# A change to a kernel

A Trainium2 kernel in raw Bass. Each change is traced through the code before it is run; then its result is given, and at the end why.

## The inputs

From the reference program:

~~~python
kernel_name = 'mk_conv_preact_d2_conv_nchw1024_r2_dc38d5'
_drawn_inputs = setup_inputs
def setup_inputs(seed: int=0):
    np.random.seed(seed)
    _w = jnp.asarray
    def _rec_inputs():
        import jax
        import jax.numpy as jnp
        _gk = jax.random.key(seed)
        x = -0.000125 + 0.9999 * jax.random.normal(jax.random.fold_in(_gk, 1), (8, 512, 32, 32), jnp.float32)
        return x
    x = _rec_inputs()
    def _L0_conv_setup():
        import jax, jax.numpy as jnp
        import numpy as np
        CS = 5
        PAD = CS // 2
        EPS = 1e-12
        key = jax.random.key(seed)
        k1, k2, k3 = jax.random.split(key, 3)
        B, C, H, W = (8, 512, 32, 32)
        OC, INC = (512, C + CS * CS)
        feature = jax.random.normal(k1, (B, C, H, W), dtype=jnp.float32)
        conv_w = jax.random.normal(k2, (OC, INC), dtype=jnp.float32) * 0.02
        conv_b = jax.random.normal(k3, (OC,), dtype=jnp.float32) * 0.02
        return {'feature': feature, 'conv_w': conv_w, 'conv_b': conv_b}
    _L0_conv_all = _L0_conv_setup()
    _L0_conv_in = {k: v for k, v in _L0_conv_all.items() if k in ('conv_w', 'conv_b')}
    del _L0_conv_all
    def _L1_conv_setup():
        import jax, jax.numpy as jnp
        import numpy as np
        K = 5
        PAD = K // 2
        EPS = 1e-12
        key = jax.random.key(seed)
        k1, k2, k3 = jax.random.split(key, 3)
        b, c, h, w = (8, 512, 32, 32)
        out_ch = 512
        feature = jax.random.normal(k1, (b, c, h, w), dtype=jnp.float32)
        conv_w = jax.random.normal(k2, (out_ch, c + K * K), dtype=jnp.float32) * 0.02
        conv_b = jax.random.normal(k3, (out_ch,), dtype=jnp.float32) * 0.02
        return {'feature': feature, 'conv_w': conv_w, 'conv_b': conv_b}
    _L1_conv_all = _L1_conv_setup()
    _L1_conv_in = {k: v for k, v in _L1_conv_all.items() if k in ('conv_w', 'conv_b')}
    del _L1_conv_all
    return {'x': x, 'L0_conv_conv_w': _L0_conv_in['conv_w'], 'L0_conv_conv_b': _L0_conv_in['conv_b'], 'L1_conv_conv_w': _L1_conv_in['conv_w'], 'L1_conv_conv_b': _L1_conv_in['conv_b']}
def setup_inputs(seed=0):
    import zlib
    import numpy as np
    out = dict(_drawn_inputs(seed))
    spreads = {}
    factors = {'L0_conv_conv_b': 4.569, 'L1_conv_conv_b': 4.788}
    for name, (base, spread) in spreads.items():
        noise = np.random.default_rng([zlib.crc32(name.encode()), seed]).standard_normal(out[name].shape)
        drawn = base * np.exp(spread * noise) if base else spread * noise
        out[name] = jnp.asarray(drawn.astype(out[name].dtype))
    for name, factor in factors.items():
        out[name] = (out[name] * factor).astype(out[name].dtype)
    return out
~~~

## The kernel

This version passes the check below. Parts that the changes do not touch are left out, as marked.

~~~python
from contextlib import ExitStack
import concourse.bass as bass
from concourse import mybir
ALU = mybir.AluOpType
ACT = mybir.ActivationFunctionType
AX = mybir.AxisListType
F32 = mybir.dt.float32
F16 = mybir.dt.float16
I32 = mybir.dt.int32
P = 128
HALF = 512
BATCHES, LAYERS = 8, 2
UNITS = BATCHES * LAYERS
LEAD = 2
RING = 4
V_SCALE = 256.0
W_SCALE = 1024.0
def unit_layer(u):
    if u <= LEAD:
        return 0
    return 1 if u % 2 or u > UNITS - LEAD - 2 else 0
def unit_batch(u):
    if u <= LEAD:
        return u
    if unit_layer(u) == 0:
        return (u + LEAD) // 2
    return (u - LEAD - 1) // 2 if u < UNITS - LEAD else u - BATCHES
ORDER = [(unit_layer(u), unit_batch(u)) for u in range(UNITS)]
assert sorted(ORDER) == [(l, b) for l in range(LAYERS) for b in range(BATCHES)]
def build(nc, x, w0, b0, w1, b1, out):
    B, C, HI, WI = x.shape
    PIX = HI * WI
    KT = C // P
    CI = w0.shape[1]
    S = 5
    R = S // 2
    NS = S * S
    GROUP = C // 32
    ROWS = P // WI
    BLOCKS = PIX // P
    BAND = (ROWS + 2 * R) * WI
    PAIRS = BLOCKS // 2
    REACH = 2 * R * WI + S
    CENTRE = R * WI + R
    SPAN = HALF // WI
    PW = WI + 2 * R
    PSZ = PW * (HI + 2 * R)
    BACK = 64
    NROWS = BACK + NS + 1
    MIR = (HI - 1) * PW + WI
    GPAD = 64
    GSZ = GPAD + BLOCKS * P * BAND + GPAD
    GROUPS = 2 * KT
    BN = 6
# ... lines 55 to 57 left out
    x_v = x.rearrange("b (t p) h w -> b p t (h w)", p=P)
    out_v = out.rearrange("b (t p) h w -> b p t (h w)", p=P)
    ctx = ExitStack()
    with ctx:
        def sb(name, shape, dt):
            return ctx.enter_context(nc.sbuf_tensor(name, shape, dt))
        def ps(name, shape, dt):
            return ctx.enter_context(nc.psum_tensor(name, shape, dt))
        def sem(name):
            return ctx.enter_context(nc.semaphore(name))
        band_dram = nc.dram_tensor("band_dram", (2, GSZ), F32)
        rows_dram = nc.dram_tensor("rows_dram", (2, (NS + 1) * PSZ), F32)
        xs = sb("xs", [P, RING, KT, PIX], F32)
        opnd = sb("opnd", [P, RING, 2, KT, PIX], F16)
        wh = sb("wh", [P, LAYERS, KT, C], F16)
        whh = sb("whh", [P, LAYERS, KT, C], F16)
        wl = sb("wl", [P, LAYERS, KT, C], F16)
        wvol = sb("wvol", [P, LAYERS, C], F16)
        vol = sb("vol", [P, PIX], F16)
        v2 = sb("v2", [P, 2, PIX], F32)
        band = sb("band", [P, PAIRS, HALF], F32)
        skew = sb("skew", [P, BLOCKS, REACH], F32)
        nbr = sb("nbr", [P, BLOCKS, NROWS], F32)
        rows = sb("rows", [NROWS, PSZ], F32)
        mirror = sb("mirror", [NS, HI * PW], F32)
        rn_far = sb("rn_far", [NS, HI * PW], F32)
        rn_own = sb("rn_own", [NS, HI * PW], F32)
        corr = sb("corr", [NS, PIX], F32)
        act_out = sb("act_out", [P, 2, HALF], F32)
        ident = sb("ident", [P, P], F32)
        avg = sb("avg", [P, P], F32)
# ... lines 89 to 103 left out
        wup = sb("wup", [P, LAYERS, KT], F32)
        wdown = sb("wdown", [P, LAYERS, KT], F32)
        bias = sb("bias", [P, LAYERS, KT], F32)
        w_raw = [opnd[:, RING - LAYERS + l, :, :, :].rearrange("p a t n -> p (a t n)").bitcast(F32)
                 [:, 0:KT * CI].rearrange("p (t n) -> p t n", t=KT) for l in range(LAYERS)]
        conv_ps = ps("conv_ps", [P, 4, HALF], F32)
        gram_ps = ps("gram_ps", [P, 2, HALF], F32)
        turn_ps = ps("turn_ps", [P, 2, HALF], F32)
        const_step = sem("const_step")
        pads_out = sem("pads_out")
        w_in = [sem(f"w_in{l}") for l in range(LAYERS)]
        x_in = [[sem(f"x_in{q}_{t}") for t in range(KT)] for q in range(2)]
        x_out = [sem(f"x_out{t}") for t in range(KT)]
        w_step = sem("w_step")
        w_scaled = sem("w_scaled")
        w_turned = sem("w_turned")
        w_high = sem("w_high")
        w_half = sem("w_half")
        w_low = sem("w_low")
# ... lines 123 to 130 left out
        band_sb = sem("band_sb")
# ... lines 132 to 140 left out
        corr_step = sem("corr_step")
        vol_high = sem("vol_high")
        vol_low = sem("vol_low")
        conv = sem("conv")
        relu = sem("relu")
        x_sum = sem("x_sum")
        CONSTS = 11
        BN_STEPS = KT + KT + 2
        GN_STEPS = 11
        RN_STEPS = 8
        CORR_STEPS = 3
        W_STEPS = 5
        W_HIGHS = KT + 2
        W_LOWS = KT + 1
        def wait(eng, s, value):
            if not isinstance(value, int) or value > 0:
                eng.wait_ge(s, value)
        def ring_slot(b):
            return b % RING
        def slots(eng, step):
            for k in range(-1, UNITS + 1):
                step(k, k, 0)
        def valid(u):
            return 0 <= u < UNITS
        def w_turned_at(l, n):
            return conv_ps[:, n, :] if l == 0 and n < KT else gram_ps[:, n % 2, :]
        FIRST_AT = lambda k0: 0 if k0 == 1 else 2
        V2_ON_POOL = (0, 1)
        AFFINE_AT = lambda k0: 0 if k0 > 1 else FIRST_AT(k0)
        NORM_AT = lambda k0: {0: 4, 1: 1}.get(k0, 2)
        TURN_AT = lambda k0: 5 if k0 == 0 else 4
        HOLD = 1
        W_AT = 3
        block = ctx.enter_context(nc.Block())
        @block.sync
        def _(sp):
            def load(b, slot, q):
                for t in range(KT):
                    sp.dma_start(xs[:, slot, t, :], x_v[b, :, t, :]).then_inc(x_in[q][t], 16)
            def load_weights(l):
                sp.dma_start(w_raw[l], weights[l].rearrange("(t p) c -> p t c", p=P)).then_inc(w_in[l], 16)
                with nc.allow_non_contiguous_dma(reason="512 bias values, once"):
                    sp.dma_start(bias[:, l, :], biases[l].rearrange("(t p) -> p t", p=P)).then_inc(w_in[l], 16)
            load(0, 0, 0)
            load(1, 1, 1)
            for l in range(LAYERS):
                load_weights(l)
            sp.wait_ge(const_step, CONSTS)
            for q in range(2):
                sp.dma_start(band_dram[q:q + 1, 0:GPAD], rows[0:1, 0:GPAD]).then_inc(pads_out, 16)
                sp.dma_start(band_dram[q:q + 1, GSZ - GPAD:GSZ], rows[0:1, 0:GPAD]).then_inc(pads_out, 16)
            sp.wait_ge(pads_out, 64)
            sp.wait_ge(bn_step, BN_STEPS)
            load(2, 2, 0)
            def tile_out(k, k0, i, t):
                b = unit_batch(k0 - 1) + 2 * i
                sp.wait_ge(x_sum, GROUPS * (k - 1) + 2 * t + 2)
                sp.dma_start(out_v[b, :, t, :], xs[:, ring_slot(b), t, :]).then_inc(x_out[t], 16)
            def tile_in(k, k0, i, t):
                b_0 = unit_batch(k0 - 1)
                b = b_0 + 2 * i
                if b_0 + RING < BATCHES:
                    sp.wait_ge(x_out[t], 16 * (b + 1))
                    sp.dma_start(xs[:, ring_slot(b), t, :], x_v[b + RING, :, t, :]).then_inc(x_in[b_0 % 2][t], 16)
            def band_through_dram(k, q):
                for p in range(PAIRS):
                    sp.wait_ge(band_sb, PAIRS * k + p + 1)
                    dst = bass.AP(band_dram, q * GSZ + GPAD + 2 * p * P * BAND,
                                  [[BAND, P], [P * BAND, 2], [1, BAND]])
                    sp.dma_start(dst, band[:, p, :].rearrange("p (a n) -> p a n", a=2)).then_inc(band_out, 16)
                sp.wait_ge(band_out, 16 * PAIRS * (k + 1))
                src = bass.AP(band_dram, q * GSZ + GPAD - R, [[BAND + 1, P], [P * BAND, BLOCKS], [1, REACH]])
                sp.dma_start(skew[:, :, :], src).then_inc(skew_in, 16)
# ... lines 214 to 217 left out
                             rows[BACK:NROWS, :]).then_inc(rows_out, 16)
            def views_from_dram(k, q):
                sp.wait_ge(rows_out, 16 * (k + 1))
                base = q * (NS + 1) * PSZ
                sp.dma_start(mirror[:, 0:MIR],
                             bass.AP(rows_dram, base, [[S * PSZ + 1, S], [PSZ + PW, S], [1, MIR]])
                             ).then_inc(mirror_in, 16)
# ... lines 225 to 228 left out
                             bass.AP(rows_dram, base + NS * PSZ + R * PW + R, [[0, NS], [1, MIR]])
                             ).then_inc(mirror_in, 16)
            def step(k, k0, i):
                finished = valid(k0 - 1) and unit_layer(k0 - 1) == 1
                if valid(k0):
                    band_through_dram(k, k0 % 2)
                if k0 == 0:
                    sp.wait_ge(bn_step, 2 * BN_STEPS)
                    load(3, 3, 1)
                if finished:
                    tile_out(k, k0, i, 0)
                    tile_in(k, k0, i, 0)
                    tile_out(k, k0, i, 1)
                if valid(k0):
                    rows_to_dram(k, k0 % 2)
                if finished:
                    tile_in(k, k0, i, 1)
                if valid(k0):
                    views_from_dram(k, k0 % 2)
                if finished:
                    for t in range(2, KT):
                        tile_out(k, k0, i, t)
                    for t in range(2, KT):
                        tile_in(k, k0, i, t)
            slots(sp, step)
            for t in range(KT):
                sp.wait_ge(x_out[t], 16 * BATCHES)
        @block.gpsimd
        def _(pool):
# ... lines 258 to 270 left out
            pool.memset(rows[:, :], 0.0).then_inc(const_step, 1)
            pool.memset(band[:, 0, 0:R * WI], 0.0).then_inc(const_step, 1)
            pool.memset(band[:, PAIRS - 1, HALF - R * WI:HALF], 0.0).then_inc(const_step, 1)
            pool.memset(vol[:, :], 0.0).then_inc(const_step, 1)
            pool.memset(wvol[:, :, :], 0.0).then_inc(const_step, 1)
            pool.memset(nbr[:, :, NS:BACK], 0.0).then_inc(const_step, 1)
            def scaled_weights(l):
                pool.wait_ge(w_step, W_STEPS * (l + 1))
                for m in range(KT):
                    last = pool.tensor_scalar(w_raw[l][:, m, :], w_raw[l][:, m, :], wup[:, l, m:m + 1], W_SCALE,
                                              ALU.mult, ALU.mult)
                last.then_inc(w_scaled, 1)
            def half_weights(l):
                for t in range(KT):
                    pool.wait_ge(w_high, W_HIGHS * l + t + 1)
                    pool.tensor_scalar(whh[:, l, t, :], wh[:, l, t, :], 0.5, 1.0, ALU.mult, ALU.mult
                                       ).then_inc(w_half, 1)
            def correlation(k):
                own = rows[0:NS, :].rearrange("s (h w) -> s h w", w=PW)[:, R:R + HI, R:R + WI]
                mir, far, near = (a[:, :].rearrange("s (h w) -> s h w", w=PW)[:, :, 0:WI]
                                  for a in (mirror, rn_far, rn_own))
                dst = corr[:, :].rearrange("s (h w) -> s h w", w=WI)
                pool.wait_ge(mirror_in, 48 * (k + 1))
                pool.wait_ge(rows_v, k + 1)
                pool.wait_ge(rows_a, k + 1)
                pool.tensor_tensor(mir, mir, near, ALU.mult).then_inc(corr_step, 1)
                wait(pool, vol_low, k)
                wait(pool, vol_high, 2 * k)
                pool.tensor_tensor(dst, own, far, ALU.mult).then_inc(corr_step, 1)
                pool.wait_ge(corr_step, CORR_STEPS * k + 2)
                pool.tensor_tensor(dst, dst, mir, ALU.add).then_inc(corr_step, 1)
            def double_tiles(u):
                pool.wait_ge(gn_step, GN_STEPS * (u + 1))
                for t in range(KT):
                    wait(pool, low, KT * u + t - 1)
                    pool.tensor_scalar(v2[:, t % 2, :], xs[:, ring_slot(unit_batch(u)), t, :],
                                       affine[:, 1, 0, t:t + 1], affine[:, 1, 1, t:t + 1], ALU.mult, ALU.add
                                       ).then_inc(twice, 1)
            def step(k, k0, i):
                if k0 == 0:
                    scaled_weights(0)
                if k0 + 1 in V2_ON_POOL:
                    double_tiles(k0 + 1)
                if k0 == 0:
                    half_weights(0)
                if valid(k0):
                    correlation(k)
                if k0 == 0:
                    scaled_weights(1)
                    half_weights(1)
            slots(pool, step)
        @block.tensor
        def _(pe):
# ... lines 324 to 329 left out
            def turn_weights(l, n):
                pe.wait_ge(w_scaled, l + 1)
                bank = w_turned_at(l, n)
                if l == 0 and n == KT:
                    pe.wait_ge(band_sb, PAIRS * 2)
                if l == 1:
                    pe.wait_ge(w_low, W_LOWS + max(n - 1, 0))
                for m in range(KT):
                    cols = slice(n * P, (n + 1) * P) if n < KT else slice(C, CI)
                    last = pe.transpose(bank[0:cols.stop - cols.start, m * P:(m + 1) * P],
                                        w_raw[l][:, m, cols], ident[:, :])
                last.then_inc(w_turned, 1)
            def channels(u, slot, l, g):
                m, n = g // 2, g % 2
                wait(pe, relu, GROUPS * u + g - 3)
                for t in range(KT):
                    for w, part in ((wh, 0), (wl, 0), (whh, 1)):
                        pe.matmul(conv_ps[:, g % 4, :], w[:, l, t, m * P:(m + 1) * P],
                                  opnd[:, slot, part, t, n * HALF:(n + 1) * HALF],
                                  start=(t == 0 and w is wh), stop=False)
            def volume(l, g):
                m, n = g // 2, g % 2
                pe.matmul(conv_ps[:, g % 4, :], wvol[0:96, l, m * P:(m + 1) * P],
                          vol[0:96, n * HALF:(n + 1) * HALF], start=False, stop=True).then_inc(conv, 1)
            def step(k, k0, i):
                if valid(k0):
                    slot = k0 % RING
                    pe.wait_ge(high, KT * (k + 1))
                    pe.wait_ge(low, KT * (k + 1))
                    if k0 == 2:
                        pe.wait_ge(w_low, W_LOWS * LAYERS)
                    for p in range(PAIRS):
                        wait(pe, band_sb, PAIRS * k + p - 1)
                        for j in range(2 * p, 2 * p + 2):
# ... lines 364 to 371 left out
                                                     start=(t == 0 and part == 0),
                                                     stop=(t == KT - 1 and part == 1))
                        last.then_inc(gram, 1)
                u0 = k0 - 1
                if valid(u0):
                    u = k - 1
                    l = unit_layer(u0)
                    slot = u0 % RING
                for g in range(GROUPS):
                    if valid(k0 + 1) and g == (1 if k0 == 1 else 2):
                        average(k + 1)
                    if k0 == 0 and g == 3:
                        for n in range(KT):
                            turn_weights(0, n)
                    if k0 == 1 and g == 1:
                        turn_weights(0, KT)
                    if k0 == 1 and g >= W_AT:
                        turn_weights(1, g - W_AT)
                    if valid(k0) and g == TURN_AT(k0):
                        pe.wait_ge(rn_step, RN_STEPS * (k + 1))
# ... lines 392 to 394 left out
                            last = pe.transpose(turn_ps[0:NROWS, j * P // HALF, j * P % HALF:j * P % HALF + P],
                                                nbr[:, j, :], ident[:, :])
                        last.then_inc(turned, 1)
                    if not valid(u0):
                        continue
                    if u0 in (0, LEAD + 1) and g == 0:
                        pe.wait_ge(w_half, KT * (l + 1))
                        pe.wait_ge(w_low, W_LOWS * l + KT)
                    channels(u, slot, l, g)
                    hold = 3 if u0 == UNITS - 1 else HOLD
                    if u0 in (0, LEAD + 1) and g == hold:
                        pe.wait_ge(w_low, W_LOWS * (l + 1))
                    if g == hold:
                        pe.wait_ge(vol_high, 2 * (u + 1))
                        pe.wait_ge(vol_low, u + 1)
                        for h in range(hold):
                            volume(l, h)
                    if g >= hold:
                        volume(l, g)
            slots(pe, step)
        @block.scalar
        def _(act):
            act.wait_ge(const_step, CONSTS)
            act.activation(carrier[:, 8:9], ident[:, 0:1], ACT.Sqrt)
            def high_weights(l, n):
                act.wait_ge(w_turned, (KT + 1) * l + n + 1)
                if n < KT:
                    act.activation(wh[:, l, n, :], w_turned_at(l, n), ACT.Copy).then_inc(w_high, 1)
                    return
                for at in (0, 32):
                    act.activation(wvol[at:at + NS, l, :], w_turned_at(l, n)[0:NS, :], ACT.Copy
                                   ).then_inc(w_high, 1)
            def norm_tile(u, u0, i, t):
                xt = xs[:, ring_slot(unit_batch(u0) + 2 * i), t, :]
                act.activation(opnd[:, u0 % RING, 0, t, :], xt, ACT.Identity, bias=affine[:, 0, 1, t:t + 1],
                               scale=affine[:, 0, 0, t:t + 1]).then_inc(high, 1)
            def volume_high(u):
                act.wait_ge(corr_step, CORR_STEPS * (u + 1))
                wait(act, conv, GROUPS * u)
                for at in (0, 64):
                    act.activation(vol[at:at + NS, :], corr[:, :], ACT.Copy, scale=V_SCALE / 2
                                   ).then_inc(vol_high, 1)
            def step(k, k0, i):
                u0, u = k0 - 1, k - 1
                for p in range(PAIRS):
                    if valid(k0):
                        act.wait_ge(gram, PAIRS * k + p + 1)
                        if p == 0:
                            wait(act, band_out, 16 * PAIRS * k)
                        a = R * WI if p == 0 else 0
                        z = HALF - (R * WI if p == PAIRS - 1 else 0)
                        act.activation(band[:, p, a:z], gram_ps[:, p % 2, a:z], ACT.Copy).then_inc(band_sb, 1)
                if valid(u0):
                    volume_high(u)
                if k0 == 1:
                    high_weights(0, KT)
                for g in range(GROUPS):
                    if k0 == 1 and g >= W_AT:
                        high_weights(1, g - W_AT)
                    if g == FIRST_AT(k0) and valid(k0 + 1):
                        act.wait_ge(gn_step, GN_STEPS * (k + 1) + 4)
# ... lines 456 to 460 left out
                    if 0 <= t < KT and valid(k0 + 1):
                        if t == 0:
                            act.wait_ge(gn_step, GN_STEPS * (k + 2))
                        if k0 in (1, 2):
                            act.wait_ge(w_turned, (KT + 1) * k0)
                        norm_tile(k + 1, k0 + 1, i, t)
                    if k0 == 0 and g == 7:
                        for n in range(KT):
                            high_weights(0, n)
                    if g == TURN_AT(k0) and valid(k0):
                        act.wait_ge(turned, k + 1)
# ... lines 472 to 485 left out
        def _(dve):
            dve.wait_ge(const_step, CONSTS)
            def carry_dve(at):
                dve.memset(carrier[:, at:at + 1], 0.0)
            def unit_stats(k, k0, i):
                u, u0 = k + 1, k0 + 1
                b_0 = unit_batch(u0)
                slot = ring_slot(b_0 + 2 * i)
                base = BN_STEPS * u
                if unit_layer(u0) == 1:
                    wait(dve, x_sum, GROUPS * (u - 2))
                    if not isinstance(u, int):
                        carry_dve(KT)
                for t in range(KT):
                    if unit_layer(u0) == 0:
                        dve.wait_ge(x_in[b_0 % 2][t], 16 * (b_0 // 2 + 1 + i))
                        if not isinstance(u, int):
                            carry_dve(t)
                    for h in range(2):
                        last = dve.bn_stats(stats[:, t, h, :], xs[:, slot, t, h * HALF:(h + 1) * HALF])
                    last.then_inc(bn_step, 1)
                if k0 >= 0:
                    dve.wait_ge(group_avg, u)
                wait(dve, bn_step, base + KT)
                if not isinstance(u, int):
                    carry_dve(KT + 1)
                for t in range(KT):
                    dve.bn_aggr(mv[:, t, :], stats[:, t, :, :].rearrange("p h s -> p (h s)")).then_inc(bn_step, 1)
                dve.wait_ge(bn_step, base + 2 * KT)
                dve.tensor_tensor(gtmp[:, :], mv[:, :, 0], mv[:, :, 0], ALU.mult).then_inc(bn_step, 1)
                dve.wait_ge(bn_step, base + 2 * KT + 1)
                dve.tensor_tensor(mv[:, :, 1], mv[:, :, 1], gtmp[:, :], ALU.add).then_inc(bn_step, 1)
                if valid(k0 - 1):
                    volume_low(k)
            def unit_affine(k, k0):
                u = k + 1
                base = GN_STEPS * u
# ... lines 523 to 548 left out
            def low_tile(k, k0, i, t):
                u, slot = k + 1, (k0 + 1) % RING
                dve.wait_ge(gn_step, GN_STEPS * (k + 2))
                if k0 + 1 not in V2_ON_POOL:
                    wait(dve, low, KT * u + t - 1)
                    dve.tensor_scalar(v2[:, t % 2, :], xs[:, ring_slot(unit_batch(k0 + 1) + 2 * i), t, :],
                                      affine[:, 1, 0, t:t + 1], affine[:, 1, 1, t:t + 1], ALU.mult, ALU.add
                                      ).then_inc(twice, 1)
                dve.wait_ge(high, KT * u + t + 1)
                dve.wait_ge(twice, KT * u + t + 1)
                dve.scalar_tensor_tensor(out=opnd[:, slot, 1, t, :], in0=opnd[:, slot, 0, t, :], scalar=-2.0,
                                         in1=v2[:, t % 2, :], op0=ALU.mult, op1=ALU.add).then_inc(low, 1)
            def volume_low(k):
                u = k - 1
                dve.wait_ge(vol_high, 2 * u + 1)
                dve.scalar_tensor_tensor(out=vol[32:32 + NS, :], in0=corr[:, :], scalar=V_SCALE / 2,
                                         in1=vol[0:NS, :], op0=ALU.mult, op1=ALU.subtract).then_inc(vol_low, 1)
            def norms(k):
                base = RN_STEPS * k
                dve.wait_ge(skew_in, 16 * (k + 1))
# ... lines 569 to 614 left out
            def low_weights(l, n):
                if n < KT:
                    dve.wait_ge(w_high, W_HIGHS * l + n + 1)
                    dve.tensor_tensor(wl[:, l, n, :], w_turned_at(l, n), wh[:, l, n, :], ALU.subtract
                                      ).then_inc(w_low, 1)
                    return
                dve.wait_ge(w_high, W_HIGHS * (l + 1))
                dve.tensor_tensor(wvol[64:64 + NS, l, :], w_turned_at(l, n)[0:NS, :], wvol[0:NS, l, :],
                                  ALU.subtract).then_inc(w_low, 1)
            def step(k, k0, i):
                u0, u = k0 - 1, k - 1
                if valid(k0 + 1):
                    unit_stats(k, k0, i)
                elif valid(u0):
                    volume_low(k)
                if k0 == 0:
                    scale_weights(0)
                if k0 == 1:
                    low_weights(0, KT)
                for g in range(GROUPS):
                    if k0 == 1 and g >= W_AT:
                        low_weights(1, g - W_AT)
                    if g == AFFINE_AT(k0) and valid(k0 + 1):
                        unit_affine(k, k0)
# ... lines 639 to 644 left out
                    if 0 <= t < KT and valid(k0 + 1):
                        low_tile(k, k0, i, t)
                    if k0 == 0 and g == 7:
                        for n in range(KT):
                            low_weights(0, n)
                        scale_weights(1)
                    if k0 != 0 and g == TURN_AT(k0) and valid(k0):
                        first_rows(k)
                    if valid(u0):
                        m, n = g // 2, g % 2
                        xt = xs[:, ring_slot(unit_batch(u0) + 2 * i), m, n * HALF:(n + 1) * HALF]
                        dve.wait_ge(relu, GROUPS * u + g + 1)
                        dve.tensor_tensor(xt, xt, act_out[:, g % 2, :], ALU.add).then_inc(x_sum, 1)
            slots(dve, step)
_INS = ['x', 'L0_conv_conv_w', 'L0_conv_conv_b', 'L1_conv_conv_w', 'L1_conv_conv_b']
def kernel(**inputs):
    import numpy as _np
    import concourse.bacc as _bacc
    from concourse import mybir as _mybir
    from concourse.bass_utils import run_bass_kernel_spmd as _run
    nc = _bacc.Bacc("TRN2", target_bir_lowering=False, num_devices=1)
    arrays, args = {}, []
    for name in _INS:
        a = _np.ascontiguousarray(inputs[name])
        arrays[f"in_{name}_dram"] = a
        args.append(nc.dram_tensor(f"in_{name}_dram", a.shape, _mybir.dt.from_np(a.dtype), kind="ExternalInput").ap())
    x = arrays["in_x_dram"]
    out = nc.dram_tensor("out_0_dram", x.shape, _mybir.dt.from_np(x.dtype), kind="ExternalOutput").ap()
# ... lines 673 to 676 left out
~~~

## The check

Each version is built for the chip and then run in the instruction-level simulator with its race detector on. The run must end, and the outputs must be finite and agree with the reference within bounds. A version can fail by a data race, a semaphore race, a deadlock, NaN or inf, wrong values, a read of memory that it has not written, or a refusal by the build. The simulator fills memory that was never written with NaN and refuses most reads of bytes that still belong to an earlier tile.

## Change 1, to the kernel above

~~~diff
--- before.py
+++ after.py
@@ -11,20 +11,16 @@
 HALF = 512
 BATCHES, LAYERS = 8, 2
 UNITS = BATCHES * LAYERS
-LEAD = 2
+TEAM = 4
+LAG = 2
 RING = 4
+XRING = 5
 V_SCALE = 256.0
 W_SCALE = 1024.0
 def unit_layer(u):
-    if u <= LEAD:
-        return 0
-    return 1 if u % 2 or u > UNITS - LEAD - 2 else 0
+    return u // TEAM % LAYERS
 def unit_batch(u):
-    if u <= LEAD:
-        return u
-    if unit_layer(u) == 0:
-        return (u + LEAD) // 2
-    return (u - LEAD - 1) // 2 if u < UNITS - LEAD else u - BATCHES
+    return u // (LAYERS * TEAM) * TEAM + u % TEAM
 ORDER = [(unit_layer(u), unit_batch(u)) for u in range(UNITS)]
 assert sorted(ORDER) == [(l, b) for l in range(LAYERS) for b in range(BATCHES)]
 def build(nc, x, w0, b0, w1, b1, out):
@@ -45,7 +41,7 @@
     SPAN = HALF // WI
     PW = WI + 2 * R
     PSZ = PW * (HI + 2 * R)
-    BACK = 64
+    BACK = 32
     NROWS = BACK + NS + 1
     MIR = (HI - 1) * PW + WI
     GPAD = 64
@@ -67,13 +63,13 @@
             return ctx.enter_context(nc.semaphore(name))
         band_dram = nc.dram_tensor("band_dram", (2, GSZ), F32)
         rows_dram = nc.dram_tensor("rows_dram", (2, (NS + 1) * PSZ), F32)
-        xs = sb("xs", [P, RING, KT, PIX], F32)
+        xs = sb("xs", [P, XRING, KT, PIX], F32)
         opnd = sb("opnd", [P, RING, 2, KT, PIX], F16)
         wh = sb("wh", [P, LAYERS, KT, C], F16)
         whh = sb("whh", [P, LAYERS, KT, C], F16)
         wl = sb("wl", [P, LAYERS, KT, C], F16)
         wvol = sb("wvol", [P, LAYERS, C], F16)
-        vol = sb("vol", [P, PIX], F16)
+        vol = sb("vol", [P, 2, PIX], F16)
         v2 = sb("v2", [P, 2, PIX], F32)
         band = sb("band", [P, PAIRS, HALF], F32)
         skew = sb("skew", [P, BLOCKS, REACH], F32)
@@ -82,7 +78,6 @@
         mirror = sb("mirror", [NS, HI * PW], F32)
         rn_far = sb("rn_far", [NS, HI * PW], F32)
         rn_own = sb("rn_own", [NS, HI * PW], F32)
-        corr = sb("corr", [NS, PIX], F32)
         act_out = sb("act_out", [P, 2, HALF], F32)
         ident = sb("ident", [P, P], F32)
         avg = sb("avg", [P, P], F32)
@@ -104,15 +99,16 @@
         wup = sb("wup", [P, LAYERS, KT], F32)
         wdown = sb("wdown", [P, LAYERS, KT], F32)
         bias = sb("bias", [P, LAYERS, KT], F32)
-        w_raw = [opnd[:, RING - LAYERS + l, :, :, :].rearrange("p a t n -> p (a t n)").bitcast(F32)
-                 [:, 0:KT * CI].rearrange("p (t n) -> p t n", t=KT) for l in range(LAYERS)]
+        w_raw = [a[:, 0:KT * CI].rearrange("p (t n) -> p t n", t=KT) for a in (
+            opnd[:, RING - 1, :, :, :].rearrange("p a t n -> p (a t n)").bitcast(F32),
+            xs[:, XRING - 1, :, :].rearrange("p t n -> p (t n)"))]
         conv_ps = ps("conv_ps", [P, 4, HALF], F32)
         gram_ps = ps("gram_ps", [P, 2, HALF], F32)
         turn_ps = ps("turn_ps", [P, 2, HALF], F32)
         const_step = sem("const_step")
         pads_out = sem("pads_out")
         w_in = [sem(f"w_in{l}") for l in range(LAYERS)]
-        x_in = [[sem(f"x_in{q}_{t}") for t in range(KT)] for q in range(2)]
+        x_in = [[sem(f"x_in{q}_{t}") for t in range(KT)] for q in range(XRING)]
         x_out = [sem(f"x_out{t}") for t in range(KT)]
         w_step = sem("w_step")
         w_scaled = sem("w_scaled")
@@ -156,12 +152,16 @@
             if not isinstance(value, int) or value > 0:
                 eng.wait_ge(s, value)
         def ring_slot(b):
-            return b % RING
+            return b % XRING
         def slots(eng, step):
-            for k in range(-1, UNITS + 1):
+            for k in range(-1, UNITS + LAG):
                 step(k, k, 0)
         def valid(u):
             return 0 <= u < UNITS
+        def corr():
+            return rn_far[:, :].rearrange("s (h w) -> s h w", w=PW)[:, :, 0:WI]
+        def image(a):
+            return a.rearrange("p (h w) -> p h w", w=WI)
         def w_turned_at(l, n):
             return conv_ps[:, n, :] if l == 0 and n < KT else gram_ps[:, n % 2, :]
         FIRST_AT = lambda k0: 0 if k0 == 1 else 2
@@ -171,18 +171,19 @@
         TURN_AT = lambda k0: 5 if k0 == 0 else 4
         HOLD = 1
         W_AT = 3
+        W1_SLOT = 3
         block = ctx.enter_context(nc.Block())
         @block.sync
         def _(sp):
-            def load(b, slot, q):
+            def load(b):
                 for t in range(KT):
-                    sp.dma_start(xs[:, slot, t, :], x_v[b, :, t, :]).then_inc(x_in[q][t], 16)
+                    sp.dma_start(xs[:, ring_slot(b), t, :], x_v[b, :, t, :]).then_inc(x_in[ring_slot(b)][t], 16)
             def load_weights(l):
                 sp.dma_start(w_raw[l], weights[l].rearrange("(t p) c -> p t c", p=P)).then_inc(w_in[l], 16)
                 with nc.allow_non_contiguous_dma(reason="512 bias values, once"):
                     sp.dma_start(bias[:, l, :], biases[l].rearrange("(t p) -> p t", p=P)).then_inc(w_in[l], 16)
-            load(0, 0, 0)
-            load(1, 1, 1)
+            load(0)
+            load(1)
             for l in range(LAYERS):
                 load_weights(l)
             sp.wait_ge(const_step, CONSTS)
@@ -191,17 +192,16 @@
                 sp.dma_start(band_dram[q:q + 1, GSZ - GPAD:GSZ], rows[0:1, 0:GPAD]).then_inc(pads_out, 16)
             sp.wait_ge(pads_out, 64)
             sp.wait_ge(bn_step, BN_STEPS)
-            load(2, 2, 0)
-            def tile_out(k, k0, i, t):
-                b = unit_batch(k0 - 1) + 2 * i
-                sp.wait_ge(x_sum, GROUPS * (k - 1) + 2 * t + 2)
+            load(2)
+            def tile_out(u, t):
+                b = unit_batch(u)
+                sp.wait_ge(x_sum, GROUPS * u + 2 * t + 2)
                 sp.dma_start(out_v[b, :, t, :], xs[:, ring_slot(b), t, :]).then_inc(x_out[t], 16)
-            def tile_in(k, k0, i, t):
-                b_0 = unit_batch(k0 - 1)
-                b = b_0 + 2 * i
-                if b_0 + RING < BATCHES:
-                    sp.wait_ge(x_out[t], 16 * (b + 1))
-                    sp.dma_start(xs[:, ring_slot(b), t, :], x_v[b + RING, :, t, :]).then_inc(x_in[b_0 % 2][t], 16)
+            def tile_in(u, t):
+                b = unit_batch(u) + XRING
+                if b < BATCHES:
+                    sp.wait_ge(x_out[t], 16 * (b - XRING + 1))
+                    sp.dma_start(xs[:, ring_slot(b), t, :], x_v[b, :, t, :]).then_inc(x_in[ring_slot(b)][t], 16)
             def band_through_dram(k, q):
                 for p in range(PAIRS):
                     sp.wait_ge(band_sb, PAIRS * k + p + 1)
@@ -218,6 +218,8 @@
                              rows[BACK:NROWS, :]).then_inc(rows_out, 16)
             def views_from_dram(k, q):
                 sp.wait_ge(rows_out, 16 * (k + 1))
+                wait(sp, vol_high, 2 * k)
+                wait(sp, vol_low, k)
                 base = q * (NS + 1) * PSZ
                 sp.dma_start(mirror[:, 0:MIR],
                              bass.AP(rows_dram, base, [[S * PSZ + 1, S], [PSZ + PW, S], [1, MIR]])
@@ -229,27 +231,29 @@
                              bass.AP(rows_dram, base + NS * PSZ + R * PW + R, [[0, NS], [1, MIR]])
                              ).then_inc(mirror_in, 16)
             def step(k, k0, i):
-                finished = valid(k0 - 1) and unit_layer(k0 - 1) == 1
+                u = k0 - LAG
+                finished = valid(u) and unit_layer(u) == 1
+                left = valid(u - 1) and unit_layer(u - 1) == 1
                 if valid(k0):
                     band_through_dram(k, k0 % 2)
                 if k0 == 0:
                     sp.wait_ge(bn_step, 2 * BN_STEPS)
-                    load(3, 3, 1)
+                    load(3)
+                if k0 == TEAM:
+                    sp.wait_ge(w_turned, LAYERS * (KT + 1))
+                    load(4)
+                if left:
+                    for t in range(KT):
+                        tile_in(u - 1, t)
                 if finished:
-                    tile_out(k, k0, i, 0)
-                    tile_in(k, k0, i, 0)
-                    tile_out(k, k0, i, 1)
+                    tile_out(u, 0)
+                    tile_out(u, 1)
                 if valid(k0):
                     rows_to_dram(k, k0 % 2)
-                if finished:
-                    tile_in(k, k0, i, 1)
-                if valid(k0):
                     views_from_dram(k, k0 % 2)
                 if finished:
                     for t in range(2, KT):
-                        tile_out(k, k0, i, t)
-                    for t in range(2, KT):
-                        tile_in(k, k0, i, t)
+                        tile_out(u, t)
             slots(sp, step)
             for t in range(KT):
                 sp.wait_ge(x_out[t], 16 * BATCHES)
@@ -271,7 +275,7 @@
             pool.memset(rows[:, :], 0.0).then_inc(const_step, 1)
             pool.memset(band[:, 0, 0:R * WI], 0.0).then_inc(const_step, 1)
             pool.memset(band[:, PAIRS - 1, HALF - R * WI:HALF], 0.0).then_inc(const_step, 1)
-            pool.memset(vol[:, :], 0.0).then_inc(const_step, 1)
+            pool.memset(vol[:, :, :], 0.0).then_inc(const_step, 1)
             pool.memset(wvol[:, :, :], 0.0).then_inc(const_step, 1)
             pool.memset(nbr[:, :, NS:BACK], 0.0).then_inc(const_step, 1)
             def scaled_weights(l):
@@ -289,16 +293,13 @@
                 own = rows[0:NS, :].rearrange("s (h w) -> s h w", w=PW)[:, R:R + HI, R:R + WI]
                 mir, far, near = (a[:, :].rearrange("s (h w) -> s h w", w=PW)[:, :, 0:WI]
                                   for a in (mirror, rn_far, rn_own))
-                dst = corr[:, :].rearrange("s (h w) -> s h w", w=WI)
                 pool.wait_ge(mirror_in, 48 * (k + 1))
                 pool.wait_ge(rows_v, k + 1)
                 pool.wait_ge(rows_a, k + 1)
                 pool.tensor_tensor(mir, mir, near, ALU.mult).then_inc(corr_step, 1)
-                wait(pool, vol_low, k)
-                wait(pool, vol_high, 2 * k)
-                pool.tensor_tensor(dst, own, far, ALU.mult).then_inc(corr_step, 1)
+                pool.tensor_tensor(far, own, far, ALU.mult).then_inc(corr_step, 1)
                 pool.wait_ge(corr_step, CORR_STEPS * k + 2)
-                pool.tensor_tensor(dst, dst, mir, ALU.add).then_inc(corr_step, 1)
+                pool.tensor_tensor(far, far, mir, ALU.add).then_inc(corr_step, 1)
             def double_tiles(u):
                 pool.wait_ge(gn_step, GN_STEPS * (u + 1))
                 for t in range(KT):
@@ -313,11 +314,12 @@
                     double_tiles(k0 + 1)
                 if k0 == 0:
                     half_weights(0)
+                if k0 == W1_SLOT:
+                    half_weights(1)
                 if valid(k0):
                     correlation(k)
-                if k0 == 0:
+                if k0 == W1_SLOT - 1:
                     scaled_weights(1)
-                    half_weights(1)
             slots(pool, step)
         @block.tensor
         def _(pe):
@@ -331,7 +333,7 @@
                 pe.wait_ge(w_scaled, l + 1)
                 bank = w_turned_at(l, n)
                 if l == 0 and n == KT:
-                    pe.wait_ge(band_sb, PAIRS * 2)
+                    pe.wait_ge(band_sb, PAIRS)
                 if l == 1:
                     pe.wait_ge(w_low, W_LOWS + max(n - 1, 0))
                 for m in range(KT):
@@ -347,16 +349,16 @@
                         pe.matmul(conv_ps[:, g % 4, :], w[:, l, t, m * P:(m + 1) * P],
                                   opnd[:, slot, part, t, n * HALF:(n + 1) * HALF],
                                   start=(t == 0 and w is wh), stop=False)
-            def volume(l, g):
+            def volume(u, l, g):
                 m, n = g // 2, g % 2
                 pe.matmul(conv_ps[:, g % 4, :], wvol[0:96, l, m * P:(m + 1) * P],
-                          vol[0:96, n * HALF:(n + 1) * HALF], start=False, stop=True).then_inc(conv, 1)
+                          vol[0:96, u % 2, n * HALF:(n + 1) * HALF], start=False, stop=True).then_inc(conv, 1)
             def step(k, k0, i):
                 if valid(k0):
                     slot = k0 % RING
                     pe.wait_ge(high, KT * (k + 1))
                     pe.wait_ge(low, KT * (k + 1))
-                    if k0 == 2:
+                    if k0 == W1_SLOT + 1:
                         pe.wait_ge(w_low, W_LOWS * LAYERS)
                     for p in range(PAIRS):
                         wait(pe, band_sb, PAIRS * k + p - 1)
@@ -372,20 +374,21 @@
                                                      start=(t == 0 and part == 0),
                                                      stop=(t == KT - 1 and part == 1))
                         last.then_inc(gram, 1)
-                u0 = k0 - 1
-                if valid(u0):
-                    u = k - 1
-                    l = unit_layer(u0)
-                    slot = u0 % RING
+                u = k0 - LAG
+                if valid(u):
+                    l = unit_layer(u)
+                    slot = u % RING
                 for g in range(GROUPS):
-                    if valid(k0 + 1) and g == (1 if k0 == 1 else 2):
+                    if valid(k0 + 1) and g == 2:
                         average(k + 1)
                     if k0 == 0 and g == 3:
-                        for n in range(KT):
+                        for n in range(KT + 1):
                             turn_weights(0, n)
-                    if k0 == 1 and g == 1:
-                        turn_weights(0, KT)
-                    if k0 == 1 and g >= W_AT:
+                        pe.wait_ge(w_half, KT)
+                        pe.wait_ge(w_low, KT)
+                    if k0 == 0 and g >= 4:
+                        channels(0, 0, 0, g - 4)
+                    if k0 == W1_SLOT and g >= W_AT:
                         turn_weights(1, g - W_AT)
                     if valid(k0) and g == TURN_AT(k0):
                         pe.wait_ge(rn_step, RN_STEPS * (k + 1))
@@ -395,22 +398,19 @@
                             last = pe.transpose(turn_ps[0:NROWS, j * P // HALF, j * P % HALF:j * P % HALF + P],
                                                 nbr[:, j, :], ident[:, :])
                         last.then_inc(turned, 1)
-                    if not valid(u0):
+                    if not valid(u):
                         continue
-                    if u0 in (0, LEAD + 1) and g == 0:
-                        pe.wait_ge(w_half, KT * (l + 1))
-                        pe.wait_ge(w_low, W_LOWS * l + KT)
-                    channels(u, slot, l, g)
-                    hold = 3 if u0 == UNITS - 1 else HOLD
-                    if u0 in (0, LEAD + 1) and g == hold:
-                        pe.wait_ge(w_low, W_LOWS * (l + 1))
-                    if g == hold:
+                    if u == TEAM and g == 0:
+                        pe.wait_ge(w_half, KT * LAYERS)
+                        pe.wait_ge(w_low, W_LOWS * LAYERS)
+                    if g == 0:
                         pe.wait_ge(vol_high, 2 * (u + 1))
                         pe.wait_ge(vol_low, u + 1)
-                        for h in range(hold):
-                            volume(l, h)
-                    if g >= hold:
-                        volume(l, g)
+                    if u == 0 and g == 0:
+                        pe.wait_ge(w_low, W_LOWS)
+                    if u > 0 or g >= 4:
+                        channels(u, slot, l, g)
+                    volume(u, l, g)
             slots(pe, step)
         @block.scalar
         def _(act):
@@ -425,17 +425,17 @@
                     act.activation(wvol[at:at + NS, l, :], w_turned_at(l, n)[0:NS, :], ACT.Copy
                                    ).then_inc(w_high, 1)
             def norm_tile(u, u0, i, t):
-                xt = xs[:, ring_slot(unit_batch(u0) + 2 * i), t, :]
+                xt = xs[:, ring_slot(unit_batch(u0)), t, :]
                 act.activation(opnd[:, u0 % RING, 0, t, :], xt, ACT.Identity, bias=affine[:, 0, 1, t:t + 1],
                                scale=affine[:, 0, 0, t:t + 1]).then_inc(high, 1)
             def volume_high(u):
                 act.wait_ge(corr_step, CORR_STEPS * (u + 1))
-                wait(act, conv, GROUPS * u)
+                wait(act, conv, GROUPS * (u - 1))
                 for at in (0, 64):
-                    act.activation(vol[at:at + NS, :], corr[:, :], ACT.Copy, scale=V_SCALE / 2
+                    act.activation(image(vol[at:at + NS, u % 2, :]), corr(), ACT.Copy, scale=V_SCALE / 2
                                    ).then_inc(vol_high, 1)
             def step(k, k0, i):
-                u0, u = k0 - 1, k - 1
+                u0 = u = k0 - LAG
                 for p in range(PAIRS):
                     if valid(k0):
                         act.wait_ge(gram, PAIRS * k + p + 1)
@@ -444,12 +444,10 @@
                         a = R * WI if p == 0 else 0
                         z = HALF - (R * WI if p == PAIRS - 1 else 0)
                         act.activation(band[:, p, a:z], gram_ps[:, p % 2, a:z], ACT.Copy).then_inc(band_sb, 1)
-                if valid(u0):
-                    volume_high(u)
-                if k0 == 1:
-                    high_weights(0, KT)
+                if valid(k0 - 1):
+                    volume_high(k0 - 1)
                 for g in range(GROUPS):
-                    if k0 == 1 and g >= W_AT:
+                    if k0 == W1_SLOT and g >= W_AT:
                         high_weights(1, g - W_AT)
                     if g == FIRST_AT(k0) and valid(k0 + 1):
                         act.wait_ge(gn_step, GN_STEPS * (k + 1) + 4)
@@ -461,11 +459,11 @@
                     if 0 <= t < KT and valid(k0 + 1):
                         if t == 0:
                             act.wait_ge(gn_step, GN_STEPS * (k + 2))
-                        if k0 in (1, 2):
-                            act.wait_ge(w_turned, (KT + 1) * k0)
+                        if k0 + 1 == RING - 1:
+                            act.wait_ge(w_turned, KT + 1)
                         norm_tile(k + 1, k0 + 1, i, t)
                     if k0 == 0 and g == 7:
-                        for n in range(KT):
+                        for n in range(KT + 1):
                             high_weights(0, n)
                     if g == TURN_AT(k0) and valid(k0):
                         act.wait_ge(turned, k + 1)
@@ -490,25 +488,19 @@
             def unit_stats(k, k0, i):
                 u, u0 = k + 1, k0 + 1
                 b_0 = unit_batch(u0)
-                slot = ring_slot(b_0 + 2 * i)
+                slot = ring_slot(b_0)
                 base = BN_STEPS * u
                 if unit_layer(u0) == 1:
-                    wait(dve, x_sum, GROUPS * (u - 2))
-                    if not isinstance(u, int):
-                        carry_dve(KT)
+                    wait(dve, x_sum, GROUPS * (u - TEAM + 1))
                 for t in range(KT):
                     if unit_layer(u0) == 0:
-                        dve.wait_ge(x_in[b_0 % 2][t], 16 * (b_0 // 2 + 1 + i))
-                        if not isinstance(u, int):
-                            carry_dve(t)
+                        dve.wait_ge(x_in[slot][t], 16 * (b_0 // XRING + 1))
                     for h in range(2):
                         last = dve.bn_stats(stats[:, t, h, :], xs[:, slot, t, h * HALF:(h + 1) * HALF])
                     last.then_inc(bn_step, 1)
                 if k0 >= 0:
                     dve.wait_ge(group_avg, u)
                 wait(dve, bn_step, base + KT)
-                if not isinstance(u, int):
-                    carry_dve(KT + 1)
                 for t in range(KT):
                     dve.bn_aggr(mv[:, t, :], stats[:, t, :, :].rearrange("p h s -> p (h s)")).then_inc(bn_step, 1)
                 dve.wait_ge(bn_step, base + 2 * KT)
@@ -516,7 +508,7 @@
                 dve.wait_ge(bn_step, base + 2 * KT + 1)
                 dve.tensor_tensor(mv[:, :, 1], mv[:, :, 1], gtmp[:, :], ALU.add).then_inc(bn_step, 1)
                 if valid(k0 - 1):
-                    volume_low(k)
+                    volume_low(k0 - 1)
             def unit_affine(k, k0):
                 u = k + 1
                 base = GN_STEPS * u
@@ -551,18 +543,17 @@
                 dve.wait_ge(gn_step, GN_STEPS * (k + 2))
                 if k0 + 1 not in V2_ON_POOL:
                     wait(dve, low, KT * u + t - 1)
-                    dve.tensor_scalar(v2[:, t % 2, :], xs[:, ring_slot(unit_batch(k0 + 1) + 2 * i), t, :],
+                    dve.tensor_scalar(v2[:, t % 2, :], xs[:, ring_slot(unit_batch(k0 + 1)), t, :],
                                       affine[:, 1, 0, t:t + 1], affine[:, 1, 1, t:t + 1], ALU.mult, ALU.add
                                       ).then_inc(twice, 1)
                 dve.wait_ge(high, KT * u + t + 1)
                 dve.wait_ge(twice, KT * u + t + 1)
                 dve.scalar_tensor_tensor(out=opnd[:, slot, 1, t, :], in0=opnd[:, slot, 0, t, :], scalar=-2.0,
                                          in1=v2[:, t % 2, :], op0=ALU.mult, op1=ALU.add).then_inc(low, 1)
-            def volume_low(k):
-                u = k - 1
+            def volume_low(u):
                 dve.wait_ge(vol_high, 2 * u + 1)
-                dve.scalar_tensor_tensor(out=vol[32:32 + NS, :], in0=corr[:, :], scalar=V_SCALE / 2,
-                                         in1=vol[0:NS, :], op0=ALU.mult, op1=ALU.subtract).then_inc(vol_low, 1)
+                dve.scalar_tensor_tensor(out=image(vol[32:32 + NS, u % 2, :]), in0=corr(), scalar=V_SCALE / 2,
+                                         in1=image(vol[0:NS, u % 2, :]), op0=ALU.mult, op1=ALU.subtract).then_inc(vol_low, 1)
             def norms(k):
                 base = RN_STEPS * k
                 dve.wait_ge(skew_in, 16 * (k + 1))
@@ -622,17 +613,17 @@
                 dve.tensor_tensor(wvol[64:64 + NS, l, :], w_turned_at(l, n)[0:NS, :], wvol[0:NS, l, :],
                                   ALU.subtract).then_inc(w_low, 1)
             def step(k, k0, i):
-                u0, u = k0 - 1, k - 1
+                u0 = u = k0 - LAG
                 if valid(k0 + 1):
                     unit_stats(k, k0, i)
-                elif valid(u0):
-                    volume_low(k)
+                elif valid(k0 - 1):
+                    volume_low(k0 - 1)
                 if k0 == 0:
                     scale_weights(0)
-                if k0 == 1:
-                    low_weights(0, KT)
+                if k0 == W1_SLOT - 1:
+                    scale_weights(1)
                 for g in range(GROUPS):
-                    if k0 == 1 and g >= W_AT:
+                    if k0 == W1_SLOT and g >= W_AT:
                         low_weights(1, g - W_AT)
                     if g == AFFINE_AT(k0) and valid(k0 + 1):
                         unit_affine(k, k0)
@@ -645,14 +636,13 @@
                     if 0 <= t < KT and valid(k0 + 1):
                         low_tile(k, k0, i, t)
                     if k0 == 0 and g == 7:
-                        for n in range(KT):
+                        for n in range(KT + 1):
                             low_weights(0, n)
-                        scale_weights(1)
                     if k0 != 0 and g == TURN_AT(k0) and valid(k0):
                         first_rows(k)
                     if valid(u0):
                         m, n = g // 2, g % 2
-                        xt = xs[:, ring_slot(unit_batch(u0) + 2 * i), m, n * HALF:(n + 1) * HALF]
+                        xt = xs[:, ring_slot(unit_batch(u0)), m, n * HALF:(n + 1) * HALF]
                         dve.wait_ge(relu, GROUPS * u + g + 1)
                         dve.tensor_tensor(xt, xt, act_out[:, g % 2, :], ALU.add).then_inc(x_sum, 1)
             slots(dve, step)
@@ -662,7 +652,7 @@
     import concourse.bacc as _bacc
     from concourse import mybir as _mybir
     from concourse.bass_utils import run_bass_kernel_spmd as _run
-    nc = _bacc.Bacc("TRN2", target_bir_lowering=False, num_devices=1)
+    nc = _bacc.Bacc("TRN2", target_bir_lowering=False, num_devices=1, dynamic_dma_scratch_size=1024)
     arrays, args = {}, []
     for name in _INS:
         a = _np.ascontiguousarray(inputs[name])
~~~

### Trace

1. The diff, in order.
 - Order: `TEAM = 4`, `LAG = 2` and `XRING = 5`; `unit_layer` and `unit_batch` are rewritten.
 - `BACK` goes from 64 to 32, so NROWS is 58; this touches `nbr`, `rows` and `turn_ps`.
 - Buffers: `xs` has 5 slots, `vol` has 2 halves, `corr` becomes a view of `rn_far`, and `w_raw[1]` moves to `xs` slot 4.
 - Semaphores: `x_in` has one set per `xs` slot.
 - sync: new loads, `tile_out`/`tile_in` by unit, and waits on `vol_high`/`vol_low` before the views.
 - gpsimd: correlation works in place in `rn_far`; layer 1 weight work moves to slots 2 and 3.
 - tensor: turns 0..KT all sit at k0 = 0, g = 3, with new waits on `w_half` and `w_low`; `channels(0, 0, 0, g - 4)` is issued early; the convolution lags by 2.
 - scalar and vector: lag 2, `high_weights(0, KT)` and `low_weights(0, KT)` move to k0 = 0, g = 7.
 - Builder: `dynamic_dma_scratch_size=1024`.

2. Order. Units 0..3 are layer 0 of batches 0..3, units 4..7 are layer 1 of the same batches, 8..11 are layer 0 of batches 4..7, and 12..15 are layer 1 of those. All 16 pairs occur once, so the assert holds. Unit 4 takes its statistics in slot 3 after `x_sum` reaches 8*(4-4+1) = 8, which is unit 0's whole sum, made in slot 2. Unit 15 waits for 96, the sums of units 0..11. Both counts agree.

3. Space, in bytes per partition.
 - `xs` 81920, `opnd` 65536, `wh`+`whh`+`wl` 24576, `wvol` 2048, `vol` 4096, `v2` 8192, `band` 8192: 194560.
 - `skew` 8*133*4 = 4256, `nbr` 8*58*4 = 1856, `rows` 5184, three views 13824, `act_out` 4096, `ident` and `avg` 1024: 30240.
 - These come to 224800. Some small tiles are left out.
 - The old total of the listed tiles is 224800 - 16384 - 2048 + 1024 + 4096 = 211488. The Trainium skill's SBUF page gives 224 KiB active less 16 KiB of descriptor scratch, about 208 KiB, so the tiles left out took at most about 1,500.
 - The new total is at most about 226,300. If the argument reserves 1024 bytes, about 228,000 is available and it fits. No DMA is issued from gpsimd in the printed lines.

4. Does the new partition base or view break an operand? `rows[BACK:NROWS]` starts at partition 32 and has 26 rows. `volume_low` reads `corr()` and `vol[0:NS]`, both starting at partition 0, and writes partition 32. The views have equal shapes, 25 x 32 x 32. Nothing illegal appears.

5. Is `rn_far` reloaded while still read? `views_from_dram` for slot k waits `vol_high` 2k and `vol_low` k, so units 0..k-1 have been read out; for k = 0 both waits drop. The in-place add waits `corr_step` 3k+2, covering both products. Closed by those waits.

6. Is `w_raw[1]` overwritten early? Batch 4 is the first to use `xs` slot 4, and `load(4)` waits `w_turned` 10, all ten turns. `w_raw[0]` is in `opnd` slot 3; `norm_tile` for unit 3 waits `w_turned` 5. Both are closed.

7. The turns at k0 = 0. `turn_weights(0, n)` for n = 0..3 writes `conv_ps` banks 0..3; n = 4 writes `gram_ps` bank 0 after `band_sb` reaches 4, which is all evacuations of slot 0. The early channels reuse the `conv_ps` banks after `pe.wait_ge(w_low, KT)`, when the vector engine has read them all. As memory accesses these are ordered. What must happen for that wait to end?

8. Tensor queue, k0 = 0. At g = 3 the five turns are issued, then `pe.wait_ge(w_half, KT)` with value 4 and `pe.wait_ge(w_low, KT)` with value 4. Only at g = TURN_AT(0) = 5 does the loop reach `pe.wait_ge(rn_step, ...)`, the `nbr` transposes and `last.then_inc(turned, 1)`. In slot -1 `valid(k0)` is false, so `turned` is 0 until g = 5 of slot 0.

9. Who raises `w_half`? `half_weights(0)` on gpsimd, which for t = 0 waits `w_high` 1 and needs `w_high` 4 for its last increment. Who raises `w_high`? Only `high_weights` on the scalar engine. Layer 0 is called from one place: `if k0 == 0 and g == 7`, for n = 0..4. `w_low` also needs `w_high`, since `low_weights(0, n)` waits on it.

10. Scalar queue, k0 = 0. The loop runs g = 0..7. At g = 5, `if g == TURN_AT(k0) and valid(k0)` holds and issues `act.wait_ge(turned, k + 1)`, value 1. That precedes g = 7 on the same in-order queue. Inside an iteration the `high_weights` test comes above the `turned` wait, but the two fire at different g, 7 and 5, so that position changes nothing.

11. Can the ring be broken? The tensor engine at g = 3 needs `w_half` 4, gpsimd needs `w_high` from scalar g = 7, scalar g = 5 needs `turned` 1, and `turned` comes from tensor g = 5, behind its own g = 3 wait. `TURN_AT` is unchanged. The Trainium skill's tensor page allows the PE to pull LDWEIGHTS ahead, but matmuls stay in program order, so the transposes at g = 5 cannot pass. In the old code g = 3 only issued four turns with no wait on their consumers, so `turned` was reachable. The lines left out of the scalar step lie outside the quoted calls, and the printed increment of `turned` is the tensor one. The ring closes on every schedule.

12. Remaining places, briefly. `volume_high(u)` waits `conv` 8*(u-1), which frees the `vol` half used by unit u-2. Unit 0's held groups 0..3 use the four `conv_ps` banks and are closed by `volume` in slot 2. `tile_in` waits `x_out[t]` for batch b-5 before reloading. No earlier race shows up before slot 0, g = 3. `scale_weights`, `first_rows` and parts of `step` are left out and are not needed.

13. Weighing. The space total fits and the new buffer reuse is ordered by waits. The certain fault is the cycle of tensor g = 3, gpsimd and scalar g = 5 in slot 0, before any output is written. The forecast is that the run stops there with the engines waiting on each other.

Verdict before the run: it deadlocks (chance of passing: 3 in 100).

### Result

The version deadlocked.

~~~text
DeadlockException: Deadlock detected!
simulate(): machine quiescent with 17 timeline(s) still parked — deadlock:
  core 0 I-3887: parked on SemWait { wait: SyncWait { sync_type: semaphore, id: 147, ant_name: Some("turned"), wait_mode: sem_ge_imm, wait_value: Some(1), wait_reg: None }, receive_overhead_ns: 8 }
  core 0 I-4826: parked on SemWait { wait: SyncWait { sync_type: semaphore, id: 147, ant_name: Some("turned"), wait_mode: sem_ge_imm, wait_value: Some(1), wait_reg: None }, receive_overhead_ns: 7 }
  core 0 I-518: parked on SemWait { wait: SyncWait { sync_type: semaphore, id: 131, ant_name: Some("w_high"), wait_mode: sem_ge_imm, wait_value: Some(1), wait_reg: None }, receive_overhead_ns: 35 }
[cut]
~~~

## Trying a fix

Steps 8 to 11 found it. The two parks on `turned` at 1 fit scalar g = 5 and, likely, `first_rows`; I-518 on `w_high` at 1 fits `half_weights(0)`. The message is cut. The tensor waits must follow the g = 5 increment; gram_ps reuse also lost guards.

~~~diff
--- before.py
+++ after.py
@@ -336,4 +336,5 @@
                     pe.wait_ge(band_sb, PAIRS)
                 if l == 1:
+                    pe.wait_ge(band_sb, PAIRS * (W1_SLOT + 1))
                     pe.wait_ge(w_low, W_LOWS + max(n - 1, 0))
                 for m in range(KT):
@@ -385,8 +386,9 @@
                         for n in range(KT + 1):
                             turn_weights(0, n)
+                    if k0 == 0 and g == GROUPS - 1:
                         pe.wait_ge(w_half, KT)
-                        pe.wait_ge(w_low, KT)
-                    if k0 == 0 and g >= 4:
-                        channels(0, 0, 0, g - 4)
+                        pe.wait_ge(w_low, W_LOWS)
+                        for h in range(4):
+                            channels(0, 0, 0, h)
                     if k0 == W1_SLOT and g >= W_AT:
                         turn_weights(1, g - W_AT)
~~~

At g = 7 `turned` is already 1, so scalar and vector reach their g = 7 work. `w_low` 5 keeps slot 1's gram off bank 0 until turn KT is read. `band_sb` 16 puts layer 1's turns after slot 3's evacuations, where only 14 was awaited. Both counts come from work that does not need the waiting tensor instruction. The early groups keep their four banks. Left-out helpers and later slots, which never ran, remain the risk. Chance of passing: 72 in 100.

The patched version passed the check.

The run confirms that the ring is gone; no run tested the `gram_ps` hunks alone, and the patched version was not run on a chip. It cures the fault. The early groups no longer spread over g = 4 to 7, and they wait for `w_low` 5 where 4 serves them; 5 could stand before slot 1's gram. "must follow" is false: scalar and vector work moved ahead of their `turned` waits would also do. `first_rows` was guessed at from left-out lines.

## Why change 1 failed

The old kernel issued only four turns at tensor g = 3 and waited for `w_half` in slot 1, behind slot 0's increment of `turned`. The rule is the code's: a queue cannot pass its own wait. The Trainium skill's hang page lists unsatisfiable semaphore waits as a cause, so a chip would hang too (not run).

The two `gram_ps` orders follow a second rule of the code: the quadrants of a bank that another engine reads may be rewritten only when waits order the write after those reads. Before the change, `band_sb` 8 in slot 1 stood ahead of turn KT and the layer 1 turns, and `w_low` 10 in slot 2 ahead of the next gram. The change moved turn KT to slot 0 and the layer 1 turns to slot 3. The `band_sb` wait ahead of turn KT, now 4, does not cover slot 3's copies. The `w_low` 10 wait now stands in slot 4, where it still covers the layer 1 turns but comes too late to keep slot 1's gram off turn KT. No run showed this second fault.

The trace in hindsight. The forecast was right. Steps 8 to 11 decided it, with the right ring.

Step 7 is false in "As memory accesses these are ordered", where it includes the fifth turn in `gram_ps` bank 0. `low_weights(0, KT)` reads that bank and brings `w_low` to 5. The tensor engine's `w_low` wait is 4, and slot 1's gram waits, `high` 8, `low` 8 and `band_sb` 3, do not cover that read: `low_weights` follows the last `low_tile` at g = 7. No printed line orders the overwrite.

Step 13 repeats the error in "the new buffer reuse is ordered by waits", which also fails in slot 3: `turn_weights(1, 0)` writes `gram_ps` bank 0 at g = 3 after `w_low` 5, but the printed gram waits of that slot reach only `band_sb` 14, and the copy of p = 2 out of that bank is the 15th. The patched version waits for `w_low` 5 at g = 7 of slot 0 and for `band_sb` 16 before the layer 1 turns. The deadlock came first, so neither race was run.

The results settle the left-out scalar lines of step 11: none broke the ring. The space doubt of step 3 is settled in so far as the build yielded a program.

To carry over. When a wait for another engine's product moves earlier in an unrolled loop, list what this queue still has to signal after it, and check by iteration number, not by order inside the body, whether the producer, or any engine it depends on, waits for one of those signals first.
